# A change to a kernel

A Trainium2 kernel in raw Bass. Each change is traced through the code before it is run; then its result is given, and at the end why.

## The inputs

From the reference program:

~~~python
kernel_name = 'mk_perceiver_d2_seqx_r4_59e694'
~~~

The reference program's inputs, by name, type and shape:

~~~text
x: float32 [1, 128, 256]
ctx_1024: float32 [1, 12544, 256]
mask_Bx1xSxS2_ik1: int32 [1, 1, 128, 12544]
L0_xattn_Wq: float32 [256, 256]
L0_xattn_bq: float32 [256]
L0_xattn_Wk: float32 [256, 256]
L0_xattn_bk: float32 [256]
L0_xattn_Wv: float32 [256, 256]
L0_xattn_bv: float32 [256]
L0_xattn_Wo: float32 [256, 256]
L0_xattn_bo: float32 [256]
L0_attn_wq: float32 [256, 256]
L0_attn_wk: float32 [256, 256]
L0_attn_wv: float32 [256, 256]
L0_attn_wgq: float32 [256, 128]
L0_attn_wgk: float32 [256, 128]
L0_attn_wgv: float32 [256, 128]
L0_attn_r_out_w: float32 [128, 256]
L0_attn_gate_local_w: float32 [16, 16]
L0_attn_gate_remote_w: float32 [16, 16]
L0_attn_w_out: float32 [256, 256]
L0_ffn_W_gate: float32 [256, 8]
L0_ffn_W_in: float32 [8, 256, 1024]
L0_ffn_b_in: float32 [8, 1024]
L0_ffn_W_out: float32 [8, 1024, 256]
L0_ffn_b_out: float32 [8, 256]
L1_xattn_ln_g: float32 [256]
L1_xattn_ln_b: float32 [256]
L1_xattn_Wq: float32 [256, 1024]
L1_xattn_Wkv: float32 [256, 2048]
L1_xattn_Wm: float32 [256, 1024]
L1_xattn_Wo: float32 [1024, 256]
L1_xattn_bo: float32 [256]
L1_attn_Wq: float32 [256, 256]
L1_attn_Wk: float32 [256, 256]
L1_attn_Wv: float32 [256, 256]
L1_attn_Wo: float32 [256, 256]
L1_ffn_Wr: float32 [256, 16]
L1_ffn_br: float32 [16]
L1_ffn_W1: float32 [16, 256, 1024]
L1_ffn_b1: float32 [16, 1024]
L1_ffn_W2: float32 [16, 1024, 256]
L1_ffn_b2: float32 [16, 256]
~~~

## The kernel

This version passes the check below. Parts that the changes do not touch are left out, as marked.

~~~python
import numpy as np
import concourse.bass as bass
from concourse import mybir
from concourse.alu_op_type import AluOpType as ALU
from contextlib import ExitStack
ACT = mybir.ActivationFunctionType
AX = mybir.AxisListType
FP32 = mybir.dt.float32
FP16 = mybir.dt.float16
INT32 = mybir.dt.int32
P = 128
D = 256
DC = D // P
KEYS = 12544
TILES = 7
BLK = TILES * P
NBLK = KEYS // BLK
HEADS = 16
SPLIT = 4
WSCALE = 16.0
MASKED = -1.0e12
HUGE = 3.0e38
HID = 1024
HT = HID // P
SLOTS = 2
class Cross:
    def __init__(self, name, head_dim, feature_cols, masked, sem):
        self.name = name
        self.dv = head_dim
        self.cols = feature_cols
        self.masked = masked
        self.together = 64 // head_dim if head_dim < 64 else 2
        self.width = P // self.together
        self.used = HEADS // self.together * P
        self.heads_per_turn = max(32 // head_dim, 1)
        self.slots = 2 * self.together
        self.before = self.context_groups() + [("natural", 0, t) for t in range(TILES)] \
            + [("keys", x) for x in self.keys_at(-1)]
        self.first, self.body, self.final = ([g for h in range(HEADS) for g in self.period(h, kind)]
                                             for kind in ("first", "body", "final"))
        self.epilogue = [g for h in range(HEADS, HEADS + 4) for g in self.period(h, "final")]
        self.banks = {g: j % 3 for j, g in enumerate(self.body)}
        for k in (0, 1):
            for r in range(2):
                self.banks["probs", HEADS - 2 + k, r] = self.banks["probs", k - 2, r]
        self.banks["factors", 1] = self.banks["factors", -1]
        self.ctx_in = sem(name + "_ctx_in")
        self.ring_full = [sem(f"{name}_ring_full{i}") for i in range(3)]
        self.ring_free = [sem(f"{name}_ring_free{i}") for i in range(3)]
        self.high = sem(name + "_high")
        self.scores = sem(name + "_scores")
        self.blkmax = sem(name + "_blkmax")
        self.negmax = sem(name + "_negmax")
        self.probs = sem(name + "_probs")
        self.shift = sem(name + "_shift")
        self.corr = sem(name + "_corr")
        self.sums = sem(name + "_sums")
        self.pv = sem(name + "_pv")
        self.scaled = sem(name + "_scaled")
        self.acc = sem(name + "_acc")
    def context_groups(self):
        return [("context", c, r) for c in range(DC) for r in range(2)]
    def keys_at(self, h):
        ahead = {7: (h + 1, h + 2), 6: ()}.get(h % 8, (h + 2,))
        return [k % HEADS // self.heads_per_turn for k in ahead if k % self.heads_per_turn == 0]
    def natural_at(self, h):
        tiles = {2: (0,), 3: (1, 2), 4: (3,), 5: (4, 5), 6: (6,)}
        return (1 if h < HEADS // 2 else 0), tiles.get(h % (HEADS // 2), ())
    def context_at(self, h):
        return {7: self.context_groups()[0:2], 8: self.context_groups()[2:3], 9: self.context_groups()[3:4]}.get(h, [])
    def period(self, h, kind):
        last = kind == "final"
        keys = [("keys", x) for x in self.keys_at(h)] if h < HEADS - last else []
        turned = [("probs", h - 2, r) for r in range(2)] if h - 2 < HEADS and not (kind == "first" and h < 2) else []
        half, tiles = self.natural_at(h)
        nat = [("natural", half, t) for t in tiles] if h < (HEADS // 2 if last else HEADS) else []
        if h % 8 != 2:
            return keys + nat[0:1] + turned[0:1] + nat[1:2] + turned[1:2] + ([] if last else self.context_at(h))
        factors = [("factors", h // 8 - 1)] if not (kind == "first" and h == 2) else []
        return keys + turned + factors + nat
    def count(self, b, group, what):
        done = lambda groups: sum(1 for g in groups if what(g))
        upto = lambda groups: done(groups[:groups.index(group) + 1])
        if isinstance(b, int) and b == 0:
            return done(self.before) + upto(self.first)
        if isinstance(b, int) and b == NBLK - 1:
            start = done(self.before + self.first) + (NBLK - 2) * done(self.body)
            if group in self.final:
                return start + upto(self.final)
            return start + done(self.final) + upto(self.epilogue)
        return b * done(self.body) + (done(self.before + self.first) - done(self.body) + upto(self.body))
    def at(self, b, group):
        bank = self.banks[group]
        return bank, self.count(b, group, lambda g: self.banks[g] == bank)
    def at_first(self, group):
        bank = self.banks[group]
        return bank, sum(1 for g in self.before[:self.before.index(group) + 1] if self.banks[g] == bank)
    def high_at(self, b, group):
        return self.count(b, group, lambda g: g[0] in ("natural", "probs", "context"))
    def last_in_banks(self, groups):
        return list({self.banks[g]: g for g in groups}.values())
    def weighted_at(self, h):
        late = self.together + 2
        return (h - late) // self.together if (h - late) % self.together == 0 else None
def perceiver(nc, a, out):
    ctx = ExitStack()
    with ctx:
        def sb(name, shape, dt=FP32):
            return ctx.enter_context(nc.sbuf_tensor(name, shape, dt))
        def sem(name):
            return ctx.enter_context(nc.semaphore(name))
# ... lines 112 to 119 left out
        stages = {}
        def place(name):
            phase, _, step = name.partition(".")
            return (step, shared[step].index(phase) + 1) if step in shared else (name, 1)
        def stage(name):
            key = place(name)[0]
            if key not in stages:
                stages[key] = sem("step_" + key.replace(".", "_"))
            return stages[key]
        X = sb("X", [P, D])
# ... lines 130 to 145 left out
        vals = sb("vals", [P, TILES * 2048], FP16)
        probs = sb("probs", [P, 2, 1024])
        probsT = sb("probsT", [P, 8, 2, BLK], FP16)
# ... lines 149 to 157 left out
        O = sb("O", [P, 1024])
# ... lines 159 to 207 left out
        attn = kflat[:, 4224:4224 + D]
        kflat16 = probsT[:, :, :, :].rearrange("p a b c -> p (a b c)")
        qx = kflat16[:, 0:4096]
        qhi = kflat16[:, 4096:5120]
# ... lines 212 to 218 left out
        gv_nat = kflat[0:64, 3584:3712]
        rem = kflat[:, 3712:3840]
        xpool = kflat[:, 3840:3968].rearrange("p (c n) -> p c n", c=DC)
        k_self = kflat[:, 6144:7168].rearrange("p (t n) -> p t n", t=8)
        v_ext = kflat[:, 2048:2048 + HEADS * 17].rearrange("p (h d) -> p h d", h=HEADS)
        sp_z, sp_a, sp_w, sp_u = (kflat[:, 4096 + 512 * i:4096 + 512 * (i + 1)] for i in range(4))
        wT = wide_b.rearrange("p (w c n) -> p w c n", w=4, c=DC)
        ps_s = ctx.enter_context(nc.psum_tensor("ps_s", [P, 4 * 512], FP32))
        ps_ring = ctx.enter_context(nc.psum_tensor("ps_ring", [P, 2 * 512], FP32))
        ps_o = ctx.enter_context(nc.psum_tensor("ps_o", [P, 2 * 512], FP32))
        ps_s16 = ps_s[:, :].bitcast(FP16)
        RING = (ps_ring[:, 0:512], ps_ring[:, 512:1024], ps_o[:, 512:1024])
        L0 = Cross("x0", 16, 512, True, sem)
        L1 = Cross("x1", 64, 1024, False, sem)
        def by_row(L):
            return factors[:, 0:HEADS * L.width].rearrange("p (h w) -> p h w", h=HEADS)
        def natural(L, t, heads, part):
            per = 2 * L.cols
            v = vals[:, t * per:(t + 1) * per].rearrange("p (h part d) -> p h part d", part=2, d=L.dv)
            return v[:, heads, part, :]
        def natural_group(L, half, t, part):
            units = L.cols // L.dv // 2
            return natural(L, t, slice(half * units, (half + 1) * units), part)
        def stationary(L, t, head, parts):
            unit = head // 8 * 16 + 8 + head % 8 if L is L0 else head
            at = t * 2 * L.cols + unit * 2 * L.dv
            return vals[:, at + parts.start * L.dv:at + parts.stop * L.dv]
        mask_in = sem("mask_in")
        mask_converted = sem("mask_converted")
        mask_ready = sem("mask_ready")
        expert_in = [sem(f"expert_in{s}") for s in range(SLOTS)]
        hid_full = sem("hid_full")
        hid_ready = sem("hid_ready")
        y_full = sem("y_full")
        y_added = sem("y_added")
        loads = {k: sem("load_" + k) for k in ("x", "x0", "x0b", "la", "f0", "x1", "x1big", "la1", "f1")}
        stored = sem("stored")
        act_step = sem("act_step")
        dve_step = sem("dve_step")
        pool_step = sem("pool_step")
        def chunked(w):
            return w.rearrange("(c p) n -> p c n", p=P)
        def row(v, n=D):
            return v.rearrange("(a n) -> a n", a=1).broadcast_to([P, n])
        LOADS = {
# ... lines 264 to 297 left out
        def arrived(eng, key):
            eng.wait_ge(loads[key], 16 * len(LOADS[key]))
        def after(eng, name):
            eng.wait_ge(stage(name), place(name)[1])
        def expert_rounds(eng, E, body):
            body(0)
            with eng.Fori(0, E // SLOTS - 1) as i:
                body(i + 1)
        block = ctx.enter_context(nc.Block())
        @block.sync
        def _(sp):
            def load(key):
                for dst, src in LOADS[key]:
                    with nc.allow_non_contiguous_dma(reason="a bias vector of 256 values as columns"):
                        sp.dma_start(dst, src).then_inc(loads[key], 16)
            def load_bias_rows():
                after(sp, "bvcol")
                load("x0b")
            def ctx_load(L, b):
                sp.dma_start(ctx_nat[:, :, :], ctx_blocks[b]).then_inc(L.ctx_in, 16)
            def mask_load(b):
                sp.dma_start(mask_raw[:, :], mask_blocks[b]).then_inc(mask_in, 16)
            def expert_load(w1, w2, e, slot):
                sp.dma_start(win[:, slot, :, :], w1[e].rearrange("(c p) n -> p c n", p=P)).then_inc(expert_in[slot], 16)
                sp.dma_start(wout[:, slot, :, :], w2[e].rearrange("(t p) n -> p t n", p=P)).then_inc(expert_in[slot], 16)
            def ctx_stream(L):
                bank, seq = L.at_first(L.context_groups()[-1])
                sp.wait_ge(L.ring_full[bank], seq)
                ctx_load(L, 1)
                if L.masked:
                    sp.wait_ge(mask_ready, 1)
                    mask_load(1)
                with sp.Fori(0, NBLK - 2) as i:
                    bank, seq = L.at(i, L.context_groups()[-1])
                    sp.wait_ge(L.ring_full[bank], seq)
                    ctx_load(L, i + 2)
                    if L.masked:
# ... lines 335 to 358 left out
            for s in range(SLOTS):
                sp.wait_ge(y_full, 8 - SLOTS + s + 1)
                expert_load(*w1, s, s)
            ctx_stream(L1)
            with sp.Fori(0, 16 // SLOTS - 1) as i:
                for s in range(SLOTS):
# ... lines 365 to 368 left out
            sp.wait_ge(stored, 16)
        @block.gpsimd
        def _(pool):
            count = [0]
            def link(ins):
                count[0] += 1
                ins.then_inc(pool_step, 1)
                pool.wait_ge(pool_step, count[0])
            link(pool.memset(ident[:, :], 0.0))
            pool.affine_select(out=ident[:, :], in_=ident[:, :], compare_op=ALU.not_equal, fill=1.0, base=0,
                               pattern=[[-1, P]], channel_multiplier=1).then_inc(stage("ident"), 1)
            pool.memset(bvcol[:, :], 0.0).then_inc(stage("bvcol"), 1)
            link(pool.memset(ident16[:, :], 0.0))
            pool.affine_select(out=ident16[:, :], in_=ident16[:, :], compare_op=ALU.not_equal, fill=1.0, base=0,
                               pattern=[[-1, P]], channel_multiplier=1).then_inc(stage("ident16"), 1)
            pool.memset(ones16[:, :], 1.0).then_inc(stage("ones16"), 1)
            link(pool.memset(headmask[:, :], 1.0))
            link(pool.affine_select(out=headmask[:, :], in_=headmask[:, :], compare_op=ALU.is_ge, fill=0.0, base=0,
                                    pattern=[[-16, 8]], channel_multiplier=1))
            pool.affine_select(out=headmask[:, :], in_=headmask[:, :], compare_op=ALU.is_ge, fill=0.0, base=15,
                               pattern=[[16, 8]], channel_multiplier=-1).then_inc(stage("headmask"), 1)
            def mask_convert(b):
                pool.wait_ge(mask_in, (b + 1) * 16)
                pool.tensor_tensor(pad[:, 1:2], headmask[:, 0:1], headmask[:, 1:2], ALU.add)
                pool.tensor_scalar(mask_raw[:, :].bitcast(FP32), mask_raw[:, :], 0.0, -MASKED, ALU.is_equal,
                                   ALU.mult).then_inc(mask_converted, 1)
            after(pool, "headmask")
            mask_convert(0)
            link(pool.memset(window[:, :], 0.0))
            link(pool.affine_select(out=window[:, :], in_=window[:, :], compare_op=ALU.is_ge, fill=-HUGE, base=0,
                                    pattern=[[-1, P]], channel_multiplier=1))
            link(pool.affine_select(out=window[:, :], in_=window[:, :], compare_op=ALU.is_ge, fill=-HUGE, base=63,
                                    pattern=[[1, P]], channel_multiplier=-1))
            link(pool.memset(latmask[:, :], 0.0))
            link(pool.affine_select(out=latmask[:, :], in_=latmask[:, :], compare_op=ALU.is_ge, fill=-HUGE, base=0,
                                    pattern=[[-2, 64]], channel_multiplier=1))
            link(pool.memset(causal[:, :], 1.0))
            link(pool.affine_select(out=causal[:, :], in_=causal[:, :], compare_op=ALU.is_ge, fill=0.0, base=0,
                                    pattern=[[1, P]], channel_multiplier=-1))
            for e in range(16):
                if e < 8:
                    link(pool.memset(rev8[:, e:e + 1], float(8 - e)))
                link(pool.memset(rev16[:, e:e + 1], float(16 - e)))
            pool.memset(rev16[:, 0:1], 16.0).then_inc(stage("consts"), 1)
            with pool.Fori(0, NBLK - 1) as i:
                mask_convert(i + 1)
        @block.scalar
        def _(act):
            count = [0]
            def link(ins):
                count[0] += 1
                ins.then_inc(act_step, 1)
                act.wait_ge(act_step, count[0])
            def ln_root(tag):
                after(act, tag + ".var")
                act.activation(sd[:, 0:1], sd[:, 1:2], ACT.Sqrt).then_inc(stage(tag + ".sd"), 1)
            def leading(L, place, dst, n, scale=1.0):
                bank, seq = place
                act.wait_ge(L.ring_full[bank], seq)
                src = RING[bank][:, 0:n]
                if len(dst.shape) == 3:
                    src = src.rearrange("p (h d) -> p h d", d=L.dv)
                act.activation(dst, src, ACT.Copy, scale=scale).then_inc(L.high, 1)
            def context(L, places):
                for (_, c, r), at in places:
                    leading(L, at, ctxT[:, 0, c, r * 512:(BLK if r else 512)], 384 if r else 512)
            def naturals(L, half, tiles, at):
                for t in tiles:
                    leading(L, at(("natural", half, t)), natural_group(L, half, t, 0), L.cols // 2, 1.0 / WSCALE)
            def keys(L, x, place):
                bank, seq = place
                act.wait_ge(L.ring_full[bank], seq)
                act.activation(kT[:, x % 4, :], RING[bank].bitcast(FP16)[:, 0:BLK], ACT.Copy)\
                   .then_inc(L.ring_free[bank], 1)
            def mask_order(b, kind):
                act.wait_ge(mask_converted, b + 1)
                if kind != "first":
                    act.wait_ge(L0.negmax, b * HEADS)
                act.activation(mask_add[:, :].rearrange("q (t p) -> q t p", p=P),
                               mask_raw[:, :].bitcast(FP32).rearrange("q (p t) -> q t p", t=TILES),
                               ACT.Copy).then_inc(mask_ready, 1)
            def exps(L, b, h, kind):
                if 0 <= h < HEADS or (h == -1 and kind != "first"):
                    k = h % HEADS
                    act.wait_ge(L.negmax, b * HEADS + (h + 1))
                    if k % 8 == 0 and kind != "first":
                        act.wait_ge(L.sums, b * 2 + (k // 8 - 1))
                    src = masked_s[:, k % 2, :] if L.masked else ps_s[:, 1024 * (k % 2):1024 * (k % 2) + BLK]
                    act.activation(probs[:, k % 2, 0:BLK], src, ACT.Exp, bias=negcur[:, k:k + 1],
                                   scale=-1.0 if L.masked else 1.0,
                                   accum_out=rowsum[:, k:k + 1]).then_inc(L.probs, 1)
            def period(L, b, h, kind):
                groups = L.period(h, kind)
                if L.masked and h == 0:
                    mask_order(b, kind)
                exps(L, b, h - 1, kind)
                for g in groups:
                    if g[0] == "keys" and g[1] % 2 == 0:
                        keys(L, g[1], L.at(b, g))
                    if g[0] == "probs":
                        _, k, r = g
                        leading(L, L.at(b, g), probsT[:, k % L.slots, 0, r * 512:(BLK if r else 512)],
                                384 if r else 512)
                    if g[0] == "natural":
                        naturals(L, g[1], (g[2],), lambda g: L.at(b, g))
                if h % 8 == 1 and not (kind == "first" and h == 1):
                    q = (h // 8 + 1) % 2
                    act.wait_ge(L.shift, b * 2 + h // 8)
                    act.activation(by_row(L)[:, 8 * q:8 * q + 8, :],
                                   shift[:, 8 * q:8 * q + 8].unsqueeze(2).broadcast_to([P, 8, L.width]),
                                   ACT.Exp).then_inc(L.corr, 1)
                context(L, [(g, L.at(b, g)) for g in groups if g[0] == "context"])
            def cross(L):
                context(L, [(g, L.at_first(g)) for g in L.context_groups()])
                naturals(L, 0, range(TILES), L.at_first)
                keys(L, 0, L.at_first(("keys", 0)))
                for h in range(HEADS):
                    period(L, 0, h, "first")
                with act.Fori(0, NBLK - 2) as i:
                    for h in range(HEADS):
                        period(L, i + 1, h, "body")
                for h in range(HEADS + 4):
                    period(L, NBLK - 1, h, "final")
            def softmax_exps(tag, src):
                after(act, tag + ".shifted")
                act.activation(src, src, ACT.Exp).then_inc(stage(tag + ".exps"), 1)
            def experts(E, func, bias_cols, base):
                def round_of_experts(i):
                    for j in range(SLOTS):
                        for half in range(2):
                            act.wait_ge(hid_full, i * (2 * SLOTS) + ((base + j) * 2 + half + 1))
                            bank = (j % 2) * 2 + half
                            for t in range(4):
                                m = half * 4 + t
                                ins = act.activation(
                                    hT[:, j % 2, m, :], ps_s[:, bank * 512 + t * P:bank * 512 + (t + 1) * P], func,
                                    bias=bias_cols[:, bass.ds(i * (SLOTS * HT) + (j * HT + m), 1)])
                            ins.then_inc(hid_ready, 1)
                expert_rounds(act, E, round_of_experts)
            ln_root("x0")
            cross(L0)
            ln_root("la")
            softmax_exps("la.local", wide_a)
            softmax_exps("la.lat", lat_s)
            after(act, "la.gates")
            act.activation(gates[:, :], gates[:, :], ACT.Exp, scale=-1.0).then_inc(stage("la.gexp"), 1)
            ln_root("f0")
            after(act, "f0.top")
            act.activation(gate[:, 6, 0:8], gate[:, 5, 0:8], ACT.Exp).then_inc(stage("f0.exp"), 1)
            experts(8, ACT.Gelu, bin_cols, 0)
            ln_root("x1")
            ln_root("xm")
            after(act, "x1.qkT")
            act.activation(k_self, ps_s[:, 1024:2048].rearrange("p (t n) -> p t n", t=8),
                           ACT.Copy).then_inc(stage("x1.k_self"), 1)
            after(act, "x1.proj")
            act.activation(v_self[:, :], ps_o[:, :], ACT.Copy).then_inc(stage("x1.v_self"), 1)
            softmax_exps("x1.self", wide_a)
            cross(L1)
            ln_root("l1")
            after(act, "l1.abs")
            act.activation(sp_u, sp_a, ACT.Exp, scale=-1.0).then_inc(stage("l1.u"), 1)
            after(act, "l1.w")
            act.activation(sp_a, sp_w, ACT.Ln).then_inc(stage("l1.ln"), 1)
# ... lines 533 to 537 left out
        def _(dve):
            count = [0]
            def link(ins):
                count[0] += 1
                ins.then_inc(dve_step, 1)
                dve.wait_ge(dve_step, count[0])
            def layernorm(tag, src, dst, eps=1e-5):
                link(dve.bn_stats(stats[:, :], src))
                link(dve.bn_aggr(meanvar[:, :], stats[:, :]))
                dve.tensor_scalar(sd[:, 1:2], meanvar[:, 1:2], eps, None, ALU.add).then_inc(stage(tag + ".var"), 1)
                after(dve, tag + ".sd")
                link(dve.reciprocal(sd[:, 1:2], sd[:, 0:1]))
                dve.tensor_scalar(dst, src, meanvar[:, 0:1], sd[:, 1:2], ALU.subtract,
                                  ALU.mult).then_inc(stage(tag + ".xn"), 1)
            def take(tag, dst, src):
                after(dve, tag)
                dve.tensor_copy(dst, src).then_inc(stage(tag + ".sb"), 1)
            def trailing(L, place, high, dst, lead, n, scale=1.0):
                bank, _ = place
                dve.wait_ge(L.high, high)
                src = RING[bank][:, 0:n]
                if len(dst.shape) == 3:
                    src = src.rearrange("p (h d) -> p h d", d=L.dv)
                dve.scalar_tensor_tensor(out=dst, in0=src, scalar=scale, in1=lead, op0=ALU.mult,
                                         op1=ALU.subtract).then_inc(L.ring_free[bank], 1)
            def context(L, places):
                for (_, c, r), at, high in places:
                    cut = slice(r * 512, BLK if r else 512)
                    trailing(L, at, high, ctxT[:, 1, c, cut], ctxT[:, 0, c, cut], 384 if r else 512)
            def naturals(L, half, tiles, at, high):
                for t in tiles:
                    g = ("natural", half, t)
                    trailing(L, at(g), high(g), natural_group(L, half, t, 1), natural_group(L, half, t, 0),
                             L.cols // 2, 1.0 / WSCALE)
            def keys(L, x, place):
                bank, seq = place
                dve.wait_ge(L.ring_full[bank], seq)
                dve.tensor_copy(kT[:, x % 4, :], RING[bank].bitcast(FP16)[:, 0:BLK]).then_inc(L.ring_free[bank], 1)
            def maximum(L, b, h, kind):
                n = h % 2
                dve.wait_ge(L.scores, b * HEADS + (h + 1))
                s = ps_s[:, 1024 * n:1024 * n + BLK]
                if L.masked:
                    if h >= 2 or kind != "first":
                        dve.wait_ge(L.probs, b * HEADS + (h - 1))
                    if h == 0:
                        dve.wait_ge(mask_ready, b + 1)
# ... lines 585 to 592 left out
            def rescale(L, b, h):
                halves = b * 2 + h // 8
                q = (h // 8 + 1) % 2
                heads = slice(8 * q, 8 * q + 8)
                outputs = O[:, q * L.used // 2:(q + 1) * L.used // 2]
                dve.wait_ge(L.corr, halves)
                dve.wait_ge(L.probs, b * HEADS + h // 8 * 8)
                dve.tensor_copy(negprev[:, heads], negcur[:, heads])
                dve.tensor_tensor(den[:, heads], den[:, heads], by_row(L)[:, heads, 0], ALU.mult)\
                   .then_inc(L.scaled, 1)
                bank, seq = L.at(b, ("factors", h // 8 - 1))
                dve.wait_ge(L.ring_full[bank], seq)
                dve.tensor_tensor(outputs, outputs, RING[bank][:, 0:L.used // 2], ALU.mult)\
                   .then_inc(L.ring_free[bank], 1)
                dve.wait_ge(L.scaled, halves)
                dve.tensor_tensor(den[:, heads], den[:, heads], rowsum[:, heads], ALU.add).then_inc(L.sums, 1)
            def period(L, b, h, kind):
                groups = L.period(h, kind)
                halves = b * 2 + h // 8
                last_half = not (kind == "first" and h < 8)
                q = (h // 8 + 1) % 2
                heads = slice(8 * q, 8 * q + 8)
                outputs = O[:, q * L.used // 2:(q + 1) * L.used // 2]
                for g in groups:
                    if g[0] == "keys" and g[1] % 2 == 1:
                        keys(L, g[1], L.at(b, g))
                if h < HEADS:
                    maximum(L, b, h, kind)
                if h % 8 == 0 and last_half:
                    dve.wait_ge(L.negmax, b * HEADS + h)
                    dve.tensor_tensor(shift[:, heads], negcur[:, heads], negprev[:, heads],
                                      ALU.subtract).then_inc(L.shift, 1)
                for g in groups:
                    if g[0] == "probs":
                        _, k, r = g
                        cut = slice(r * 512, BLK if r else 512)
                        trailing(L, L.at(b, g), L.high_at(b, g), probsT[:, k % L.slots, 1, cut],
                                 probsT[:, k % L.slots, 0, cut], 384 if r else 512)
                    if g[0] == "factors":
                        rescale(L, b, h)
                    if g[0] == "natural":
                        naturals(L, g[1], (g[2],), lambda g: L.at(b, g), lambda g: L.high_at(b, g))
                if h % 8 == 3 and last_half:
                    bank, seq = L.at(b, ("factors", h // 8 - 1))
                    dve.wait_ge(L.ring_free[bank], seq)
                    dve.wait_ge(L.sums, halves)
                    dve.wait_ge(L.pv, halves)
                    start = q * L.used // 2 % 512
                    dve.tensor_tensor(outputs, outputs, ps_o[:, start:start + L.used // 2], ALU.add)\
                       .then_inc(L.acc, 1)
                    dve.wait_ge(L.acc, halves)
                context(L, [(g, L.at(b, g), L.high_at(b, g)) for g in groups if g[0] == "context"])
            def cross(L):
                context(L, [(g, L.at_first(g), i + 1) for i, g in enumerate(L.context_groups())])
                naturals(L, 0, range(TILES), L.at_first, lambda g: L.before.index(g) + 1)
                if L is L1:
                    keys(L, 1, L.at_first(("keys", 1)))
                for h in range(HEADS):
                    period(L, 0, h, "first")
                with dve.Fori(0, NBLK - 2) as i:
                    for h in range(HEADS):
                        period(L, i + 1, h, "body")
                for h in range(HEADS + 4):
                    period(L, NBLK - 1, h, "final")
            def split_weights(parts):
                for src, lo, n in parts:
                    link(dve.tensor_scalar(w16[:, :, 0, lo:lo + n], src, WSCALE, None, ALU.mult))
                    ins = dve.scalar_tensor_tensor(out=w16[:, :, 1, lo:lo + n], in0=src, scalar=WSCALE,
                                                   in1=w16[:, :, 0, lo:lo + n], op0=ALU.mult, op1=ALU.subtract)
                return ins
            def divide(L, tag):
                used = L.used
                link(dve.reciprocal(den[:, :], den[:, :]))
                dve.tensor_copy(by_row(L), den[:, :].unsqueeze(2).broadcast_to([P, HEADS, L.width]))\
                   .then_inc(stage(tag + ".rden"), 1)
                after(dve, tag + ".rden_rows")
                return dve.tensor_tensor(O[:, 0:used], O[:, 0:used], ps_s[:, 0:used], ALU.mult)
            def head_queries(src, e, dst):
                return dve.tensor_tensor(dst, src.unsqueeze(1).broadcast_to([P, 8, P]),
                                         headmask[:, :].unsqueeze(2).broadcast_to([P, 8, P]), ALU.mult)
            def softmax_head(tag, s, heads, keys, negmax, sums):
                s3 = s.rearrange("p (h k) -> p h k", h=heads)
                link(dve.tensor_reduce(negmax, s3, AX.X, ALU.max, negate=True))
                dve.tensor_tensor(s3, s3, negmax.unsqueeze(2).broadcast_to([P, heads, keys]),
                                  ALU.add).then_inc(stage(tag + ".shifted"), 1)
                after(dve, tag + ".exps")
                link(dve.tensor_reduce(sums, s3, AX.X, ALU.add))
# ... lines 680 to 720 left out
                def round_of_experts(i):
                    for j in range(SLOTS):
                        e = i * SLOTS + (base + j)
                        dve.wait_ge(y_full, e + 1)
                        dve.scalar_tensor_tensor(out=X[:, :], in0=ps_o[:, (j % 2) * 512:(j % 2) * 512 + D],
                                                 scalar=comb[:, bass.ds(i * SLOTS + j, 1)], in1=X[:, :],
                                                 op0=ALU.mult, op1=ALU.add).then_inc(y_added, 1)
                        dve.wait_ge(y_added, e + 1)
                expert_rounds(dve, E, round_of_experts)
            def add_projection(tag, src, bias_row=None):
                after(dve, tag)
                if bias_row is not None:
                    link(dve.tensor_tensor(X[:, :], X[:, :], rows[:, bias_row, :], ALU.add))
                link(dve.tensor_tensor(X[:, :], X[:, :], src, ALU.add))
# ... lines 735 to 871 left out
            cross(L1)
            divide(L1, "x1").then_inc(stage("x1.done"), 1)
            add_projection("x1.out", ps_o[:, 0:D], BO1)
            layernorm("l1", X[:, :], xn[:, :])
# ... lines 876 to 918 left out
        def _(pe):
            def turn(src, dst, n):
                for t in range(n):
                    ins = pe.transpose(dst[:, t * P:(t + 1) * P], src[:, t * P:(t + 1) * P], ident[:, :])
                return ins
            def project(dst, lhs, rhs, chunks=DC):
                for c in range(chunks):
                    ins = pe.matmul(dst, lhs(c), rhs(c), start=c == 0, stop=c == chunks - 1)
                return ins
            def turn_norm(tag, ready, src):
                after(pe, ready)
                turn(src, ps_ring[:, 0:D], DC).then_inc(stage(tag), 1)
            RANGES = ((0, SPLIT), (SPLIT, TILES))
            def claim(L, place):
                bank, seq = place
                if not (isinstance(seq, int) and seq == 1):
                    pe.wait_ge(L.ring_free[bank], seq - 1)
                return RING[bank]
            def filled(L, place, ins):
                ins.then_inc(L.ring_full[place[0]], 1)
            def out_of_ring(L, places):
                for bank, seq in places:
                    pe.wait_ge(L.ring_free[bank], seq)
            def context(L, g, at):
                _, c, r = g
                dst = claim(L, at)
                t0, t1 = RANGES[r]
                for t in range(t0, t1):
                    ins = pe.transpose(dst[:, (t - t0) * P:(t - t0 + 1) * P], ctx_nat[:, t, c * P:(c + 1) * P],
                                       ident[:, :])
                filled(L, at, ins)
            def project_keys(L, half, t, at):
                w = L.cols // 2
                dst = claim(L, at)[:, 0:w]
                bias = L is L0
                passes = [(c, x, y) for c in range(DC) for x, y in ((0, 0), (0, 1), (1, 0))]
                for i, (c, x, y) in enumerate(passes):
                    ins = pe.matmul(dst, ctxT[:, x, c, t * P:(t + 1) * P], w16[:, c, y, half * w:(half + 1) * w],
                                    start=i == 0, stop=i == len(passes) - 1 and not bias)
                if bias:
                    ins = pe.matmul(dst[:, 0:P], ones16[:, :], bk16[:, half * P:(half + 1) * P], start=False, stop=True)
                filled(L, at, ins)
            def turn_keys(L, x, at, block):
                dst = claim(L, at).bitcast(FP16)
                if x * L.heads_per_turn % 8 == 0:
                    half = x * L.heads_per_turn // 8
                    tiles = L.last_in_banks([("natural", half, t) for t in range(TILES)])
                    out_of_ring(L, [block(g) for g in tiles if L.banks[g] != at[0]])
                if L is L0:
                    first_col = x // 4 * 512 + x % 4 * 64
                    pe.transpose(dst[:, 0:P], vals[:, first_col:first_col + P], ident16[:, :])
                else:
                    first_col = x * P
                for t in range(TILES):
                    o = t * 2 * L.cols + first_col
                    if L is L0:
                        for copy in range(2):
                            ins = pe.transpose(dst[64 * copy:64 * copy + 64, t * P:(t + 1) * P], vals[:, o:o + 64],
                                               ident16[:, :])
                    else:
                        ins = pe.transpose(dst[:, t * P:(t + 1) * P], vals[:, o:o + P], ident16[:, :])
                filled(L, at, ins)
            def scores(L, b, h, kind):
                n = h % 2
                x = h // L.heads_per_turn
                if h >= 2:
                    if h % L.heads_per_turn == 0:
                        out_of_ring(L, [L.at(b, ("keys", x))])
                elif kind == "first":
                    out_of_ring(L, [L.at_first(("keys", x))])
                else:
                    out_of_ring(L, [L.at(b - 1, ("keys", x))])
                if h >= 2 or kind != "first":
                    pe.wait_ge(L.negmax if L.masked else L.probs, b * HEADS + (h - 1))
                passes = 1 if L is L0 else 2
                for t0, t1 in RANGES:
                    for i in range(passes):
                        ins = pe.matmul(ps_s[:, 1024 * n + t0 * P:1024 * n + t1 * P], q16[:, h, i, :],
                                        kT[:, x % 4, t0 * P:t1 * P], start=i == 0, stop=i == passes - 1)
                ins.then_inc(L.scores, 1)
            def weighted(L, b, h, g):
                if h > 0:
                    out_of_ring(L, [L.at(b, ("probs", h - 3, r)) for r in range(2)])
                else:
                    out_of_ring(L, [L.at(b - 1, ("probs", HEADS - 3, r)) for r in range(2)])
                groups = HEADS // L.together
                in_half = g % (groups // 2)
                halves = b * 2 + (h - L.together - 2) // 8
                if in_half == 0 and not (isinstance(halves, int) and halves == 0):
                    pe.wait_ge(L.acc, halves)
                both = slice(0, 2)
                passes = ((both, 0), (both, 1)) if L is L0 else ((slice(0, 1), 0), (slice(0, 1), 1), (slice(1, 2), 0))
                start = g % groups * P % 512
                for t in range(TILES):
                    for i, (v, p) in enumerate(passes):
                        for k in range(L.together):
                            head = (g * L.together + k) % HEADS
                            ins = pe.matmul(ps_o[k * L.width:(k + 1) * L.width, start:start + P],
                                            stationary(L, t, head, v),
                                            probsT[:, head % L.slots, p, t * P:(t + 1) * P],
                                            start=t == 0 and i == 0,
                                            stop=t == TILES - 1 and i == len(passes) - 1)
                if in_half == groups // 2 - 1:
                    ins.then_inc(L.pv, 1)
            def period(L, b, h, kind):
                groups = L.period(h, kind)
                last_half = not (kind == "first" and h < 8)
                if h < HEADS:
                    scores(L, b, h, kind)
                group = L.weighted_at(h)
                if kind == "first" and group is not None and group < 0:
                    group = None
                for g in groups:
                    at = L.at(b, g)
                    if g[0] == "keys":
                        turn_keys(L, g[1], at, lambda g: L.at(b, g))
                    if g[0] == "probs":
                        _, k, r = g
                        t0, t1 = RANGES[r]
                        if r == 0:
                            pe.wait_ge(L.probs, b * HEADS + (h - 1))
                        filled(L, at, turn(probs[:, k % 2, t0 * P:t1 * P], claim(L, at), t1 - t0))
                    if g[0] == "factors":
                        half_groups = HEADS // L.together // 2
# ... lines 1043 to 1057 left out
            def per_row(groups, dst):
                for i, g in enumerate(groups):
                    ins = pe.transpose(dst[:, i * P:(i + 1) * P], factors[:, g * P:(g + 1) * P], ident[:, :])
                return ins
            def cross(L):
                pe.wait_ge(L.ctx_in, 16)
                for g in L.context_groups():
                    context(L, g, L.at_first(g))
                out_of_ring(L, [L.at_first(c) for c in L.last_in_banks(L.context_groups())])
                for t in range(TILES):
                    project_keys(L, 0, t, L.at_first(("natural", 0, t)))
                for x in L.keys_at(-1):
                    turn_keys(L, x, L.at_first(("keys", x)), L.at_first)
                for h in range(HEADS):
                    period(L, 0, h, "first")
                with pe.Fori(0, NBLK - 2) as i:
                    for h in range(HEADS):
                        period(L, i + 1, h, "body")
                for h in range(HEADS + 4):
                    period(L, NBLK - 1, h, "final")
            def experts(tag, E, base):
# ... lines 1079 to 1082 left out
                pe.matmul(ps_o[:, 512:512 + D], combT[0:E, :], b_out[0:E, :], start=True,
                          stop=True).then_inc(stage(tag + ".bias_ps"), 1)
                after(pe, tag + ".bias.sb")
                after(pe, tag + ".bias_used")
                def round_of_experts(i):
                    for j in range(SLOTS):
# ... lines 1089 to 1091 left out
                        for half in range(2):
                            if not fresh:
                                pe.wait_ge(hid_ready, e * 2 + (half - 3))
                            for t in range(4):
                                m = half * 4 + t
# ... lines 1097 to 1102 left out
                        for half in range(2):
                            pe.wait_ge(hid_ready, e * 2 + (half + 1))
                            for t in range(4):
                                m = half * 4 + t
# ... lines 1107 to 1148 left out
            pe.matmul(ps_ring[:, 0:512], qT[:, 4, :], kflat[:, 2048:2560], start=True,
                      stop=True).then_inc(stage("la.scores"), 1)
            after(pe, "la.local.exps")
            turn(wide_a, ps_s, HEADS).then_inc(stage("la.turned"), 1)
            after(pe, "la.turned.sb")
            for h in range(HEADS):
# ... lines 1155 to 1169 left out
            pe.matmul(ps_ring[:, 512:512 + D], qT[:, 0, :], la_rout[:, :], start=True,
                      stop=True).then_inc(stage("la.rproj"), 1)
            turn_norm("la.attnT", "la.attn", xn)
            after(pe, "la.attnT.sb")
# ... lines 1174 to 1206 left out
            after(pe, "x1.self.exps")
            turn(wide_a, ps_s, HEADS).then_inc(stage("x1.turned"), 1)
            after(pe, "x1.turned.sb")
            after(pe, "x1.v_self")
# ... lines 1211 to 1263 left out
_OUT_SHAPE = (1, P, D)
def kernel(**inputs):
# ... lines 1266 to 1269 left out
    for name, value in inputs.items():
        v = np.ascontiguousarray(value)
        arrays[f"in_{name}_dram"] = v
        args[name] = nc.dram_tensor(f"in_{name}_dram", v.shape, mybir.dt.from_np(v.dtype), kind="ExternalInput").ap()
    out = nc.dram_tensor("out_0_dram", _OUT_SHAPE, FP32, kind="ExternalOutput").ap()
# ... lines 1275 to 1278 left out
~~~

## The check

Each version is built for the chip and then run in the instruction-level simulator with its race detector on. The run must end, and the outputs must be finite and agree with the reference within bounds. A version can fail by a data race, a semaphore race, a deadlock, NaN or inf, wrong values, a read of memory that it has not written, or a refusal by the build. The simulator fills memory that was never written with NaN and refuses most reads of bytes that still belong to an earlier tile.

## Change 1, to the kernel above

~~~diff
--- before.py
+++ after.py
@@ -24,11 +24,12 @@
 HT = HID // P
 SLOTS = 2
 class Cross:
-    def __init__(self, name, head_dim, feature_cols, masked, sem):
+    def __init__(self, name, head_dim, feature_cols, masked, whole, sem):
         self.name = name
         self.dv = head_dim
         self.cols = feature_cols
         self.masked = masked
+        self.whole = whole
         self.together = 64 // head_dim if head_dim < 64 else 2
         self.width = P // self.together
         self.used = HEADS // self.together * P
@@ -96,7 +97,8 @@
         bank = self.banks[group]
         return bank, sum(1 for g in self.before[:self.before.index(group) + 1] if self.banks[g] == bank)
     def high_at(self, b, group):
-        return self.count(b, group, lambda g: g[0] in ("natural", "probs", "context"))
+        halved = ("natural", "context") if self.whole else ("natural", "probs", "context")
+        return self.count(b, group, lambda g: g[0] in halved)
     def last_in_banks(self, groups):
         return list({self.banks[g]: g for g in groups}.values())
     def weighted_at(self, h):
@@ -228,20 +230,23 @@
         ps_o = ctx.enter_context(nc.psum_tensor("ps_o", [P, 2 * 512], FP32))
         ps_s16 = ps_s[:, :].bitcast(FP16)
         RING = (ps_ring[:, 0:512], ps_ring[:, 512:1024], ps_o[:, 512:1024])
-        L0 = Cross("x0", 16, 512, True, sem)
-        L1 = Cross("x1", 64, 1024, False, sem)
+        L0 = Cross("x0", 16, 512, True, True, sem)
+        L1 = Cross("x1", 64, 1024, False, False, sem)
+        values0 = vals[:, TILES * 1024:].bitcast(FP32).rearrange("p (t h d) -> p t h d", t=TILES, h=HEADS)
+        probsT0 = probsT[:, :, :, :].rearrange("p a b c -> p a (b c)").bitcast(FP32)
         def by_row(L):
             return factors[:, 0:HEADS * L.width].rearrange("p (h w) -> p h w", h=HEADS)
         def natural(L, t, heads, part):
-            per = 2 * L.cols
+            per = L.cols if L.whole else 2 * L.cols
             v = vals[:, t * per:(t + 1) * per].rearrange("p (h part d) -> p h part d", part=2, d=L.dv)
             return v[:, heads, part, :]
         def natural_group(L, half, t, part):
-            units = L.cols // L.dv // 2
+            units = (8 if L.whole else L.cols // L.dv // 2)
             return natural(L, t, slice(half * units, (half + 1) * units), part)
         def stationary(L, t, head, parts):
-            unit = head // 8 * 16 + 8 + head % 8 if L is L0 else head
-            at = t * 2 * L.cols + unit * 2 * L.dv
+            if L.whole:
+                return values0[:, t, head, :]
+            at = t * 2 * L.cols + head * 2 * L.dv
             return vals[:, at + parts.start * L.dv:at + parts.stop * L.dv]
         mask_in = sem("mask_in")
         mask_converted = sem("mask_converted")
@@ -378,6 +383,7 @@
             pool.affine_select(out=ident[:, :], in_=ident[:, :], compare_op=ALU.not_equal, fill=1.0, base=0,
                                pattern=[[-1, P]], channel_multiplier=1).then_inc(stage("ident"), 1)
             pool.memset(bvcol[:, :], 0.0).then_inc(stage("bvcol"), 1)
+            pool.memset(vals[:, TILES * 1024:].bitcast(FP32), 0.0).then_inc(stage("values0"), 1)
             link(pool.memset(ident16[:, :], 0.0))
             pool.affine_select(out=ident16[:, :], in_=ident16[:, :], compare_op=ALU.not_equal, fill=1.0, base=0,
                                pattern=[[-1, P]], channel_multiplier=1).then_inc(stage("ident16"), 1)
@@ -434,7 +440,22 @@
                     leading(L, at, ctxT[:, 0, c, r * 512:(BLK if r else 512)], 384 if r else 512)
             def naturals(L, half, tiles, at):
                 for t in tiles:
-                    leading(L, at(("natural", half, t)), natural_group(L, half, t, 0), L.cols // 2, 1.0 / WSCALE)
+                    place = at(("natural", half, t))
+                    if not L.whole:
+                        leading(L, place, natural_group(L, half, t, 0), L.cols // 2, 1.0 / WSCALE)
+                        continue
+                    bank, seq = place
+                    act.wait_ge(L.ring_full[bank], seq)
+                    act.activation(natural_group(L, half, t, 0), RING[bank][:, 0:P].rearrange("p (h d) -> p h d", d=L.dv),
+                                   ACT.Copy, scale=1.0 / WSCALE)
+                    act.activation(values0[:, t, half * 8:half * 8 + 8, 0:L.dv],
+                                   RING[bank][:, P:2 * P].rearrange("p (h d) -> p h d", d=L.dv),
+                                   ACT.Copy, scale=1.0 / WSCALE).then_inc(L.high, 1)
+            def turned(L, k, r, place):
+                bank, seq = place
+                act.wait_ge(L.ring_full[bank], seq)
+                act.activation(probsT0[:, k % L.slots, 0:512], RING[bank][:, 0:512], ACT.Copy)\
+                   .then_inc(L.ring_free[bank], 1)
             def keys(L, x, place):
                 bank, seq = place
                 act.wait_ge(L.ring_full[bank], seq)
@@ -467,8 +488,11 @@
                         keys(L, g[1], L.at(b, g))
                     if g[0] == "probs":
                         _, k, r = g
-                        leading(L, L.at(b, g), probsT[:, k % L.slots, 0, r * 512:(BLK if r else 512)],
-                                384 if r else 512)
+                        if not L.whole:
+                            leading(L, L.at(b, g), probsT[:, k % L.slots, 0, r * 512:(BLK if r else 512)],
+                                    384 if r else 512)
+                        elif r == 0:
+                            turned(L, k, r, L.at(b, g))
                     if g[0] == "natural":
                         naturals(L, g[1], (g[2],), lambda g: L.at(b, g))
                 if h % 8 == 1 and not (kind == "first" and h == 1):
@@ -506,6 +530,7 @@
                             ins.then_inc(hid_ready, 1)
                 expert_rounds(act, E, round_of_experts)
             ln_root("x0")
+            after(act, "values0")
             cross(L0)
             ln_root("la")
             softmax_exps("la.local", wide_a)
@@ -568,7 +593,11 @@
                 for t in tiles:
                     g = ("natural", half, t)
                     trailing(L, at(g), high(g), natural_group(L, half, t, 1), natural_group(L, half, t, 0),
-                             L.cols // 2, 1.0 / WSCALE)
+                             P if L.whole else L.cols // 2, 1.0 / WSCALE)
+            def turned(L, k, r, place):
+                bank, seq = place
+                dve.wait_ge(L.ring_full[bank], seq)
+                dve.tensor_copy(probsT0[:, k % L.slots, 512:BLK], RING[bank][:, 0:384]).then_inc(L.ring_free[bank], 1)
             def keys(L, x, place):
                 bank, seq = place
                 dve.wait_ge(L.ring_full[bank], seq)
@@ -626,8 +655,11 @@
                     if g[0] == "probs":
                         _, k, r = g
                         cut = slice(r * 512, BLK if r else 512)
-                        trailing(L, L.at(b, g), L.high_at(b, g), probsT[:, k % L.slots, 1, cut],
-                                 probsT[:, k % L.slots, 0, cut], 384 if r else 512)
+                        if not L.whole:
+                            trailing(L, L.at(b, g), L.high_at(b, g), probsT[:, k % L.slots, 1, cut],
+                                     probsT[:, k % L.slots, 0, cut], 384 if r else 512)
+                        elif r == 1:
+                            turned(L, k, r, L.at(b, g))
                     if g[0] == "factors":
                         rescale(L, b, h)
                     if g[0] == "natural":
@@ -965,12 +997,12 @@
                     tiles = L.last_in_banks([("natural", half, t) for t in range(TILES)])
                     out_of_ring(L, [block(g) for g in tiles if L.banks[g] != at[0]])
                 if L is L0:
-                    first_col = x // 4 * 512 + x % 4 * 64
+                    first_col = x * 64
                     pe.transpose(dst[:, 0:P], vals[:, first_col:first_col + P], ident16[:, :])
                 else:
                     first_col = x * P
                 for t in range(TILES):
-                    o = t * 2 * L.cols + first_col
+                    o = t * (L.cols if L.whole else 2 * L.cols) + first_col
                     if L is L0:
                         for copy in range(2):
                             ins = pe.transpose(dst[64 * copy:64 * copy + 64, t * P:(t + 1) * P], vals[:, o:o + 64],
@@ -1007,15 +1039,16 @@
                 if in_half == 0 and not (isinstance(halves, int) and halves == 0):
                     pe.wait_ge(L.acc, halves)
                 both = slice(0, 2)
-                passes = ((both, 0), (both, 1)) if L is L0 else ((slice(0, 1), 0), (slice(0, 1), 1), (slice(1, 2), 0))
+                passes = ((both, 0),) if L.whole else ((slice(0, 1), 0), (slice(0, 1), 1), (slice(1, 2), 0))
                 start = g % groups * P % 512
                 for t in range(TILES):
                     for i, (v, p) in enumerate(passes):
                         for k in range(L.together):
                             head = (g * L.together + k) % HEADS
+                            moving = (probsT0[:, head % L.slots, t * P:(t + 1) * P] if L.whole
+                                      else probsT[:, head % L.slots, p, t * P:(t + 1) * P])
                             ins = pe.matmul(ps_o[k * L.width:(k + 1) * L.width, start:start + P],
-                                            stationary(L, t, head, v),
-                                            probsT[:, head % L.slots, p, t * P:(t + 1) * P],
+                                            stationary(L, t, head, v), moving,
                                             start=t == 0 and i == 0,
                                             stop=t == TILES - 1 and i == len(passes) - 1)
                 if in_half == groups // 2 - 1:
~~~

### Trace

1. The diff, hunk by hunk.
   - `Cross` gains `whole`, True for L0 only.
   - `high_at` drops "probs" groups for L0.
   - `values0` views `vals` from fp16 column 7168; `probsT0` views `probsT` as fp32. `natural`, `natural_group` and `stationary` change the L0 layout.
   - Pool zeroes `values0` and increments the "values0" stage.
   - ACT `naturals` issues two copies per L0 tile. `turned` on ACT takes r == 0 and increments `ring_free`.
   - ACT `period` no longer touches r == 1 for L0. `after(act, "values0")` precedes `cross(L0)`.
   - DVE `naturals` uses 128 columns. `turned` on DVE takes r == 1 only.
   - PE `turn_keys` uses `x * 64` and stride 512. `weighted` makes one fp32 pass.

2. Shapes. `vals` has 7·2048 = 14336 fp16 columns. The tail from 7168 is 3584 fp32 = 7·16·32, so `values0` is [P, 7, 16, 32], and a stationary operand is 32 columns, equal to `width` = 128/4. `probsT0` is [P, 8, 896], from 2·896 fp16 per slot. The L0 natural part is 7·512 = 3584 columns, below 7168, so the regions are disjoint. Columns 16..31 of each value unit come from the memset.

3. Do the zeros reach PE in order? Pool increments "values0", ACT waits on it, ACT's natural copies increment `high`, DVE waits on `high` and increments `ring_free`, and PE waits on `ring_free` before it turns the keys. The chain holds. Whether pre-cross setup also uses the tail cannot be settled, because the load and alias lines are left out.

4. ACT `naturals`: the first copy has no increment; the second increments `high`. The Trainium skill states that the ScalarE queue is strict FIFO and that an increment attached to an engine instruction fires on completion. DVE's `trailing` then reads part 0 and only `RING[bank][:, 0:128]`. ACT has finished with the same bank by then, so there is no bank conflict here.

5. Counts of `high`. ACT now increments for context and natural only, and `high_at` counts exactly these. In the prologue, 4 contexts then 7 naturals give 1..11, matching `before.index(g) + 1`. Closed.

6. Counts of `ring_free`. Each probs group still gives one: r = 0 from ACT, r = 1 from DVE. Can increments from two engines cross in one bank? `claim` waits for `seq - 1` before a refill, so each bank has one outstanding group. Closed.

7. `weighted` at h = 6 waits for head 3, both r. ACT's r = 0 increment follows its r = 0 copies of heads 0..2, and DVE's r = 1 likewise. The four slots of `probsT0` that group 0 reads are filled. Slot reuse: head 8 is turned at period 10, after group 0's matmuls at period 6, and PE matmuls complete in program order per the Trainium skill. Closed.

8. `turn_keys` first transposes `vals[:, first_col:first_col + P]`. For x = 7 that is 448:576, and columns 512..575 belong to tile 1, heads 0 and 1. Could this meet the natural write of tile 1, half 0, at period 11? The period's order is t1, r0, t2, r1, then keys 7 at period 12. With banks j % 3, r1 shares t1's bank, so its `claim` has already waited for t1 to be freed. For x = 3, columns 256..319 are tile 0's half 1, filled at period 2. At period 3, t2 reuses t0's bank and waits likewise. Both overhangs are ordered, and the extra result is overwritten by the copy loops.

9. Now the removed blocks and their waits. Before the change ACT called `leading` for r = 0 and for r = 1, each containing `act.wait_ge(L.ring_full[bank], seq)`. For L0 the r = 1 wait is gone from ACT: `elif r == 0: turned(...)`. What did that wait protect besides the PSUM read? It told ACT that PE had finished transposing `probs[:, k % 2, 512:896]`.

10. `probs` has two slots. ACT `exps` for head k writes `probs[:, k % 2, 0:BLK]`, over head k − 2. At ACT period h it runs first, for head h − 1, replacing head h − 3, which PE turned in period h − 1.

11. First trips, block 0.
    - ACT period 3, head 2 over head 0: head 0 was turned in period 2, whose order is turned groups then natural t0. ACT waited `ring_full` of t0, which PE fills after r1. Ordered.
    - ACT period 4, head 3 over head 1: PE period 3 is `scores(3)`, t1, r0, t2, r1. ACT in period 3 waits on t1, r0 and t2 only. PE's r1, which reads `probs[:, 1, 512:896]` of head 1, comes after t2.

12. Does another wait in `exps(3)` cover it? It waits `L.negmax` ≥ 4. DVE runs `maximum` for head 3 at the start of its period 3, after `scores` ≥ 4. PE increments `scores` for head 3 before any transpose of period 3. DVE's own wait for r1, in the new `turned`, comes after that `maximum` in the same period. Some lines of `maximum` are left out; they precede the r1 copy on DVE, and the hunks do not alter them. The `L.sums` wait applies to `k % 8 == 0`, and `mask_order` runs only at h = 0. Nothing printed links r1's completion back to ACT.

13. A middle trip: at ACT period 6, `exps` for head 5 writes slot 1, while head 3's r1 is the last PE group of period 5, after t5. The order is missing again. At period 8, after context groups in period 7 that follow r1, ACT is ordered by them. In the final block, periods 9..15 have no naturals; ACT sees r0 and at times a later even key group, so most of these trips are exposed too.

14. Concretely, PE's r1 must claim t1's bank, which needs DVE's trailing, so it may stand well behind ACT. ACT may then write head 3's exponentials into columns 512..895 while PE still has to read head 1's. The access pair is unordered whatever the timing; wrong probabilities would be the numeric effect.

15. Remaining: the two PSUM copies are legal fp32 reads, and GpSimd touches only SBUF. For fp32 stationary operands on column tiles the Trainium skill does not state a prohibition. The fault of steps 9–13 ranks first: it exists in block 0 and recurs in each block. The forecast is a data race on `probs` between ACT's `Exp` write and PE's r1 transpose read, with wrong values only a consequence behind it.

Verdict before the run: it fails with a data race (chance of passing: 4 in 100).

### Result

The version failed with a data race.

~~~text
RaceCondition: Single-core race (core 0)
WRITE(probs) without proper synchronization with prior op READ(probs) which is PE instruction #169, but this WRITE is only synchronized with PE instructions through #168.
Prior Instruction I-3877 :  PE Matmult wait:S[x0_ring_free1]>=4 out=[dt.float32@ps_ring_set+512:[[1024, 128], [1, 128]]] in=[dt.float32@ident_set:[[128, 128], [1, 128]], dt.float32@probs_set+1536:[[2048, 128], [1, 128]]] start_tensor_calc=True stop_tensor_calc=True is_transpose=True tile_size=(128, 128) tile_position=(0, 0) 
Current Instruction I-394 : ACT Activation wait:S[x0_negmax]>=4 out=[dt.float32@probs_set+1024:[[2048, 128], [1, 896]], dt.float32@rowsum_set+3:[[16, 128], [1, 1]]] in=[dt.float32@masked_s_set+896:[[1792, 128], [1, 896]], dt.float32@negcur_set+3:[[16, 128], [1, 1]], -1, 0] func=ActivationFunctionType.Exp  update:S[x0_probs]++1
~~~

## Trying a fix

Steps 9 to 13 found this fault. ACT's `Exp` I-394, waiting for `x0_negmax` >= 4, is head 3; PE #169, I-3877, reads slot 1 from column 512, the r = 1 turn. ACT is ordered only through #168. A repair must restore ACT's removed `ring_full` wait.

~~~diff
--- before.py
+++ after.py
@@ -494,4 +494,7 @@
                         elif r == 0:
                             turned(L, k, r, L.at(b, g))
+                        else:
+                            bank, seq = L.at(b, g)
+                            act.wait_ge(L.ring_full[bank], seq)
                     if g[0] == "natural":
                         naturals(L, g[1], (g[2],), lambda g: L.at(b, g))
~~~

ACT now waits for PE's r = 1 fill in each L0 period before the next `Exp` overwrites that slot. No count changes: the wait increments nothing, and PE refills the bank only after DVE, which waited for the same fill, frees it. ACT waited at this place before the change, so a deadlock is unlikely. The remaining risks are an alias of the tail of `vals` in left-out lines, and the fp32 matmuls on column tiles. Chance of passing: 82 in 100.

The patched version passed the check.

The pass confirms that the restored `act.wait_ge(L.ring_full[bank], seq)` orders ACT behind PE's r = 1 reads of `probs`, and the check reports no second fault; the patched version was not run on a chip. It cures the fault and keeps the split copies. It adds orders that `probs` does not need: in period 9, for instance, ACT waits for r1 before the factors `Exp`. The context copies lose nothing, because they wait for groups that PE fills after r1. Waiting in `exps`, just before its write, would also serve. The text before the run says that a repair must restore the `ring_full` wait, which is too strict: a wait by ACT for DVE's `ring_free` increment of the r = 1 group would order the same write.

## Why change 1 failed

The deciding rule is that engines are ordered only by semaphores; the Trainium skill calls unsynchronised access to the same memory a real hazard, so a chip is exposed too (not run). Before the change, the r = 1 `leading` call protected these lines. The last r1 transpose carries the `ring_full` increment, and the skill says PE matmuls, of which a transpose is one, complete in program order, so waiting for it covers every r1 read.

The trace in hindsight. The forecast before the run of change 1 was right. Steps 9 to 12 decided it, down to head 3 over head 1 in slot 1.

Step 13 is false in "at times a later even key group": `period` puts keys before the turned groups, and ACT's `exps` opens the next period, so no key group falls between an r1 and the overwrite. In final periods 9 to 15 nothing ACT waits for follows r1, so every one of those trips is exposed, not "most".

Step 4 leans on the strict FIFO queue for the first copy's completion; the patched version keeps that pair, which settles it for the checker alone. Steps 3 and 12 touch left-out lines: for the checker, the pass settles step 3's doubt about the tail and the message settles step 12.

To carry over. When a change takes a wait away from an engine, check every later access by that engine that the wait also ordered. Here half of a PSUM evacuation moved to another engine, and the removed `ring_full` wait had also ordered the next overwrite of the SBUF buffer from which PE filled the bank.
